# A change to a kernel

A Trainium2 kernel in raw Bass. Each change is traced through the code before it is run; then its result is given, and at the end why.

## The inputs

From the reference program:

~~~python
kernel_name = 'mk_sandwich_d1_jaxref_r8_dd99a0'
~~~

The reference program's inputs, by name, type and shape:

~~~text
L0_attn_hidden_states: float32 [16, 512, 128]
L0_attn_Wq: float32 [128, 1024]
L0_attn_Wk: float32 [128, 256]
L0_attn_Wv: float32 [128, 256]
L0_attn_Wo: float32 [1024, 128]
L0_attn_Wg1: float32 [128, 16]
L0_attn_Wg2: float32 [16, 256]
L0_attn_bg2: float32 [256]
L0_attn_g_norm_weight: float32 [64]
L0_ffn_router_w: float32 [8, 128]
L0_ffn_router_b: float32 [8]
L0_ffn_gate_w: float32 [8, 512, 128]
L0_ffn_up_w: float32 [8, 512, 128]
L0_ffn_down_w: float32 [8, 128, 512]
~~~

## The kernel

This version passes the check below. Parts that the changes do not touch are left out, as marked.

~~~python
from contextlib import ExitStack
import numpy as np
import concourse.bass as bass
from concourse import mybir
P = 128
F32 = mybir.dt.float32
U32 = mybir.dt.uint32
I32 = mybir.dt.int32
BF16 = mybir.dt.bfloat16
ALU = mybir.AluOpType
ACT = mybir.ActivationFunctionType
LOG_EXP = "natural_log_exp_and_others"
SILU = "silu_and_others"
AX = mybir.AxisListType.X
D = 64
C = 64
HID = 128
LOW = 16
PAIRS = 2
R = 4
E = 8
FF = 512
FB = FF // P
ROWS = 256
# ... lines 25 to 28 left out
C_IDENT, C_MASK, C_TRI, C_IOTA = 0, 128, 192, 320
# ... lines 30 to 35 left out
DEEP = 4
ACT_TILES = 6
C_BG = C_PAD + PAD_ROWS
# ... lines 39 to 45 stand in the diff
    NT = L // P
    T = S * L
    CAP = T + ROWS
    TILES = 2 * T // ROWS + E
    TC = T // P // TJ
    ctx = ExitStack()
    with ctx:
        def sb(name, shape, dt=F32):
            return ctx.enter_context(nc.sbuf_tensor(name, shape, dt))
        def ps(name, shape):
            return ctx.enter_context(nc.psum_tensor(name, shape, F32))
        def sem(name):
            return ctx.enter_context(nc.semaphore(name))
        xs_dram = nc.dram_tensor("expert_rows", (E * CAP + ROWS, XW), F32).ap()
        ys_dram = nc.dram_tensor("expert_out", (2 * T + ROWS, HID), F32).ap()
        x1_dram = nc.dram_tensor("after_attention", (T, HID), F32).ap()
        cst = sb("cst", [P, C_END])
        wq_sb = sb("wq_sb", [P, PAIRS, R, P])
        wk_sb = sb("wk_sb", [P, PAIRS, P])
        wv_sb = sb("wv_sb", [P, 2 * PAIRS * D])
        wo_sb = sb("wo_sb", [P, PAIRS * R, HID])
# ... lines 67 to 71 left out
        wdown_sb = sb("wdown_sb", [P, E, FB, HID])
        ident = cst[:, C_IDENT:C_IDENT + P]
        causal = cst[:, C_MASK:C_MASK + C]
        iota8 = cst[:, C_IOTA:C_IOTA + E]
# ... lines 76 to 81 stand in the diff
        tri = sb("tri", [P, P], BF16)
        ones = sb("ones", [P, P], BF16)
# ... lines 84 to 88 left out
        xnT = sb("xnT", [P, L])
        arena = sb("arena", [P, TC, TJ, HID])
        flat = arena[:].rearrange("p n j h -> p (n j h)")
        def gate_view(n):
            return flat[:, n * PAIRS * L:(n + 1) * PAIRS * L].rearrange("p (a l) -> p a l", a=PAIRS)
# ... lines 94 to 106 stand in the diff
        rs = sb("rs", [P, 2, 8])
        last_rows = flat[:, 0:2 * NT * XW].rearrange("p (k t w) -> p k t w", k=2, t=NT)
        on = flat[:, 6 * PAIRS * L:6 * PAIRS * L + 8 * P].rearrange("p (b k v) -> p b k v", b=2, k=4)
        oT = sb("oT", [P, 2, PAIRS * R, 2, C])
# ... lines 111 to 123 left out
        both = sb("both", [P, NT, E], BF16)
# ... lines 125 to 142 left out
        end_i = sb("end_i", [P, E], U32)
        xt = sb("xt", [P, 2, XW])
        tail_next = sb("tail_next", [P, 2, 2])
# ... lines 146 to 152 stand in the diff
        tln = sb("tln", [P, 2, TJ])
        trs = sb("trs", [P, DEEP, TJ])
        tmr = sb("tmr", [P, 2, TJ])
        toff = sb("toff", [P, DEEP, TJ])
# ... lines 157 to 166 stand in the diff
        pW = ps("pW", [P, 512])
        eight = [pA[0][:].rearrange("p a c -> p (a c)"), pA[1][:].rearrange("p a c -> p (a c)"), pJ[0][:], pJ[1][:],
                 pW[:], pT[:], pO[0][:].rearrange("p k v -> p (k v)"), pO[1][:].rearrange("p k v -> p (k v)")]
# ... lines 170 to 177 stand in the diff
            return b if b is not None and b < PAIRS * R else None
        def gate_bank(j, p):
            return pO[p][:].rearrange("p k v -> p (k v)") if at_start(j) else pJ[0][:]
        def state_turn(n):
            c = n // 2 - 1 if n % 2 == 0 and n >= 2 else None
            return c
# ... lines 184 to 202 left out
        kv_in = sem("kv_in")
        q_in = sem("q_in")
        rest_in = sem("rest_in")
# ... lines 206 to 212 stand in the diff
        xr_in = sem("xr_in")
        x1_out = sem("x1_out")
        xn_stat = sem("xn_stat")
        xn_rstd = sem("xn_rstd")
        xn_lnv = sem("xn_lnv")
        xn_ready = sem("xn_ready")
# ... lines 219 to 234 left out
        k_ready = sem("k_ready")
        v_psum = sem("v_psum")
        v_ready = sem("v_ready")
        q_psum = sem("q_psum")
        q_ready = sem("q_ready")
        kJ_psum = sem("kJ_psum")
        kJ_ready = sem("kJ_ready")
        upd_psum = sem("upd_psum")
        raw_ready = sem("raw_ready")
        mid_ready = sem("mid_ready")
        a_psum = sem("a_psum")
        a_ready = sem("a_ready")
# ... lines 247 to 251 left out
        on_ready = sem("on_ready")
        ot_psum = sem("ot_psum")
        ot_ready = sem("ot_ready")
# ... lines 255 to 311 left out
        def at_start(j):
            return isinstance(j, int) and j == 0
        def settle(eng):
            eng.sem_inc(settled, 1)
# ... lines 316 to 319 left out
        def wide(ap, *shape):
            return ap.to_broadcast(list(shape))
# ... lines 322 to 326 left out
        def _(sp):
# ... lines 328 to 330 left out
            sp.dma_start(wq_sb[:], wq).then_inc(q_in, 16)
# ... lines 332 to 396 left out
            for n in range(TC):
                sp.dma_start(ya[n], ysum[0, n]).then_inc(a_in[n], 16)
# ... lines 399 to 402 left out
            for n in range(TC):
# ... lines 404 to 407 left out
                sp.dma_start(ob[n], ya[n]).then_inc(c_out, 16)
            sp.wait_ge(c_out, TC * 16)
        @block.tensor
        def _(pe):
            mm, tr = nc.tensor.matmul, nc.tensor.transpose
            def norm_transposes(j, routed=False):
# ... lines 414 to 416 left out
                for t in range(NT):
                    last = tr(pW[:, t * P:(t + 1) * P], xn[:, t, :], ident)
                last.then_inc(xnT_psum, 1)
# ... lines 420 to 422 left out
            def gate_logits(j, p):
                if p == 0:
                    pe.wait_ge(xnT_ready, j + 1)
                elif not at_start(j):
                    pe.wait_ge(relz_ready, j * 2 + 1)
                mm(gate_bank(j, p), w12_sb[:, p, :], xnT[:], start=True, stop=True).then_inc(z_psum, 1)
            def project_keys(j, routed=False):
                if not at_start(j):
                    pe.wait_ge(relz_ready, j * 2 + 2)
                if not at_start(j):
                    pe.wait_ge(an_ready, j * NT - 2)
                for p in range(PAIRS):
                    if p == 1 and routed:
                        pe.wait_ge(base_ready, FIRST + j - 1)
                    mm(pJ[p][:], wk_sb[:, p, :], xnT[:], start=True, stop=True).then_inc(k_psum, 1)
            def project_values(j):
                if not at_start(j):
                    pe.wait_ge(a_ready, j * NC)
                for g in range(NT // 2):
                    for t in range(2):
# ... lines 443 to 489 stand in the diff
                if c >= 2:
                    pe.wait_ge(on_ready, i * NC + c - 1)
                else:
# ... lines 493 to 505 stand in the diff
                if c > 0:
                    pe.wait_ge(ot_ready, i * NC + c)
                for k in range(4):
                    last = tr(pT[:, k * P:(k + 1) * P], on[:, c % 2, k, :], ident)
                last.then_inc(ot_psum, 1)
            def merge_heads(i, t, more):
                pe.wait_ge(ot_ready, i * NC + 2 * t + 2)
                if t == 1 and more:
                    pe.wait_ge(relz_ready, i * 2 + 4)
                elif t == 2:
                    pe.wait_ge(an_ready, i * NT + 1)
                elif t == 3:
                    pe.wait_ge(an_ready, i * NT + 3)
                elif t == 0 and more:
                    pe.wait_ge(xnT_ready, i + 2)
                elif t == 0:
                    pe.wait_ge(an_ready, i * NT)
                for b in range(PAIRS * R):
                    last = mm(merge_bank[t], oT[:, t % 2, b, :, :].rearrange("p a c -> p (a c)"), wo_sb[:, b, :],
                              start=(b == 0), stop=(b == PAIRS * R - 1))
# ... lines 526 to 537 stand in the diff
                    if c > 0:
                        out_transposes(i, c - 1)
                    if more and c in (2, 3):
# ... lines 541 to 547 left out
            def router_transposes(i, n, rows, tiles=WHOLE):
                pe.wait_ge(x1n_ready, FIRST + i * NT + tiles[-1] + 1)
                for t in tiles:
                    last = tr(pJ[1][:, t * P:(t + 1) * P], rows[:, 0, t, 0:HID], ident)
                last.then_inc(x1nT_psum, 1)
            def logits(n, tiles=WHOLE):
                pe.wait_ge(x1nT_ready, FIRST + n + 1)
                for t in tiles:
                    last = mm(pJ[1][:, t * E:(t + 1) * E], x1nT[:, t, :], rw_sb, start=True, stop=True)
                last.then_inc(logit_psum, 1)
            def ranks(n, tiles=WHOLE):
                pe.wait_ge(both_ready, n + 1)
                for t in tiles:
# ... lines 561 to 563 left out
                    mm(o, tri[:], both[:, t, :], start=(t == tiles[0]), stop=True)
                for u in tiles:
                    last = mm(pJ[1][:, NT * E:(NT + 1) * E], ones[:], both[:, u, :],
                              start=(u == tiles[0]), stop=(u == tiles[-1]))
                last.then_inc(rank_psum, 1)
            def keep_busy(count, bank):
                for n in range(count):
                    mm(bank[:, 0:256], blank[:, 0:P], blank[:], start=True, stop=True)
            pe.wait_ge(blank_made, 1)
            keep_busy(20, pJ[1])
            pe.wait_ge(first_in, 16 * len(FIRST_W))
            gate_weights()
            keep_busy(4, pJ[1])
            norm_transposes(0)
            keep_busy(6, pJ[1])
            pe.wait_ge(w12_ready, 1)
            gate_logits(0, 0)
            gate_logits(0, 1)
            pe.wait_ge(kv_in, 16 * len(KV_W))
            project_keys(0)
# ... lines 584 to 592 stand in the diff
                chunks(i, True, routed)
# ... lines 594 to 602 stand in the diff
            chunks(S - 1, False, True)
            pe.wait_ge(base_ready, FIRST + S - 1)
            router_transposes(S - 1, S - 1, last_rows, HALVES[0])
# ... lines 606 to 613 left out
            def rows_transposed(t):
                pe.wait_ge(xt_in, t * 16 + 16)
                for k in range(2):
                    last = tr(pT[:, k * P:(k + 1) * P], xt[:, k, 0:HID], ident)
                last.then_inc(xt_psum, 1)
            pe.wait_ge(tail_in, 16 * len(BIG))
            pe.wait_ge(counts_ready, 1)
            bank = [pA[0][:].rearrange("p a c -> p (a c)"), pA[1][:].rearrange("p a c -> p (a c)"),
# ... lines 622 to 625 left out
            for e in range(E):
                with pe.Fori(0 if e == 0 else ends[e - 1], ends[e]) as t:
                    pe.wait_ge(xt_ready, t + 1)
                    for f in range(FB):
                        pe.wait_ge(h_ready, FIRST + t * FB)
# ... lines 631 to 635 left out
                    for f in range(FB):
                        pe.wait_ge(h_ready, FIRST + t * FB + f + 1)
                        for k in range(2):
                            last = mm(ybank[k], hT[:, f, k * P:(k + 1) * P], wdown_sb[:, e, f, :],
                                      start=(f == 0), stop=(f == FB - 1))
                    last.then_inc(y_psum, 1)
            halves = [slice(0, W // 2), slice(W // 2, W)]
            def lower_experts(n):
                pe.wait_ge(a_in[n], 16)
                if n == 0:
                    pe.wait_ge(h_ready, FIRST + ends[E - 1] * FB)
# ... lines 647 to 668 left out
        def _(act):
# ... lines 670 to 677 left out
            def norm_T(j):
                act.wait_ge(xnT_psum, j + 1)
                a(xnT[:], pW[:], ACT.Copy).then_inc(xnT_ready, 1)
# ... lines 681 to 703 left out
            def key_decays(j, p):
                act.wait_ge(rel_ready, j * 2 + p + 1)
                a(shrink[:, p, :], rel[:, p, :], ACT.Exp, scale=1.0 / GATE_NORMALIZER).then_inc(decay_ready, 1)
            def query_decays(j, p):
                a(grow[:, p, :], rel[:, p, :], ACT.Exp, scale=-1.0 / GATE_NORMALIZER).then_inc(decay_ready, 1)
            def steps_of(j):
                act.wait_ge(steplog_ready, j + 1)
                a(step[:, :, 0:NC - 1], step_log[:, :, 0:NC - 1], ACT.Exp,
                  scale=-1.0 / GATE_NORMALIZER).then_inc(step_ready, 1)
            def values(j, groups=range(NT // 2)):
                for g in groups:
                    act.wait_ge(v_psum, j * 2 + g + 1)
# ... lines 716 to 731 stand in the diff
                a(sq[:, c % 2, :], pO[c % 2][:].rearrange("p k v -> p (k v)"), ACT.Square)\
                    .then_inc(sq_ready, 1)
            def head_scale(i, c):
                act.wait_ge(ss_ready, i * NC + c + 1)
                a(lnss[:, c % 2, :], ss[:, c % 2, :], ACT.Ln, scale=1.0 / D, bias=eps(C_EPS_HEAD))\
# ... lines 737 to 739 left out
            def out_T(i, c):
                act.wait_ge(ot_psum, i * NC + c + 1)
                a(oT[:, (c // 2) % 2, :, c % 2, :], pT[:].rearrange("p (b c) -> p b c", c=C), ACT.Copy,
                  scale=gn_sb[:, 0:1]).then_inc(ot_ready, 1)
# ... lines 744 to 791 left out
            def router_T(n, tiles=WHOLE):
                act.wait_ge(x1nT_psum, n + 1)
                a(x1nT[:, tiles[0]:tiles[-1] + 1, :].rearrange("p t j -> p (t j)"),
                  pJ[1][:, tiles[0] * P:(tiles[-1] + 1) * P], ACT.Copy).then_inc(x1nT_ready, 1)
# ... lines 796 to 848 left out
            a(xtT[:], pT[:, 0:ROWS], ACT.Copy).then_inc(xt_ready, 1)
            def tile(t):
                for f in range(FB):
                    act.wait_ge(up_psum, t * FB + f + 1)
                    act.wait_ge(h_ready, FIRST + t * FB)
                    a(sil[:, f, :], bank[f][:, 0:ROWS], ACT.Silu).then_inc(silu_ready, 1)
                act.wait_ge(xt_psum, FIRST + t + 2)
                a(xtT[:], pT[:, 0:ROWS], ACT.Copy).then_inc(xt_ready, 1)
# ... lines 857 to 859 left out
                for k in range(2):
                    a(y[:, k, :], pO[k][:, 0, :], ACT.Copy, scale=tail[:, k, 0:1]).then_inc(y_ready, 1)
# ... lines 862 to 886 left out
        def _(dve):
# ... lines 888 to 898 left out
            def gate_scan(j, p):
                dve.wait_ge(gate_ready, j * 2 + p + 1)
                v.tensor_tensor_scan(run[:, p, :], in_chunk[:], relz[:, p, :], 0.0, ALU.mult, ALU.add)\
                    .then_inc(run_ready, 1)
            def gate_steps(j):
                dve.wait_ge(rel_ready, j * 2 + 2)
                mid = C // 2 - 1
                rn = run[:].rearrange("p a (n c) -> p a n c", c=C)
                ln = rel[:].rearrange("p a (n c) -> p a n c", c=C)
                v.tensor_tensor(step_log[:, :, 0:NC - 1], ln[:, :, 0:NC - 1, C - 1], rn[:, :, 1:NC, mid], ALU.add)\
                    .then_inc(steplog_ready, 1)
            def keys(j):
# ... lines 911 to 923 stand in the diff
                v.scalar_tensor_tensor(
                    out=qT[:, b // R, :, b % R, :], in0=four[b % 4].rearrange("p (n c) -> p n c", c=C),
                    scalar=0.0, in1=grow[:, b // R, :].rearrange("p (n c) -> p n c", c=C),
# ... lines 927 to 943 stand in the diff
                    if query_turn(n) is not None:
                        query(j, query_turn(n))
                    if state_turn(n) is not None:
                        state(j, state_turn(n))
# ... lines 948 to 958 stand in the diff
                    .then_inc(ss_ready, 1)
                if c + 2 < NC:
                    mask(i, c + 2)
                if last and c == NC - 1:
                    last_norm(i, HALVES[0])
                dve.wait_ge(rs_ready, i * NC + c + 1)
                v.tensor_tensor(
                    on[:, c % 2, :, :].rearrange("p k (h d) -> p (k h) d", d=D),
                    pO[c % 2][:].rearrange("p k (h d) -> p (k h) d", d=D),
                    wide(rs[:, c % 2, :].unsqueeze(2), P, 8, D), ALU.mult).then_inc(on_ready, 1)
# ... lines 969 to 978 left out
            def merged_apply(i, t):
                dve.wait_ge(w_rstd, i * NT + t + 1)
                dve.wait_ge(x1_ready, FIRST + i * NT)
                v.tensor_scalar(an[:, t, :], merge_bank[t], mv[:, 1, t, 0:1], rstd[:, 1, t:t + 1],
                                ALU.subtract, ALU.mult).then_inc(an_ready, 1)
            def chunks(i, more, routed):
# ... lines 985 to 988 left out
                for c in range(NC):
# ... lines 990 to 1008 left out
                    if more and c == 7:
                        dve.wait_ge(mid_ready, i * (NC - 1) + NC - 1)
# ... lines 1011 to 1027 left out
            def last_residual(t):
# ... lines 1029 to 1033 left out
                v.tensor_tensor(x1[:, t, :], an[:, t, :], xr[:, t, :], ALU.add).then_inc(x1_ready, 1)
            def last_norm(n, tiles):
                dve.wait_ge(r_rstd, n + 1)
                for t in tiles:
                    v.tensor_scalar(last_rows[:, 0, t, 0:HID], x1[:, t, :], mv[:, 2, t, 0:1], rstd[:, 2, t:t + 1],
                                    ALU.subtract, ALU.mult).then_inc(x1n_ready, 1)
            def choose(i, n, tiles=WHOLE):
# ... lines 1041 to 1043 left out
                v.tensor_tensor(logit[:, part, :],
                                pJ[1][:, tiles[0] * E:(tiles[-1] + 1) * E].rearrange("p (t e) -> p t e", e=E),
                                wide(rb_sb.unsqueeze(1), P, m, E), ALU.add).then_inc(logit_ready, 1)
# ... lines 1047 to 1058 left out
                for k in range(2):
                    v.tensor_tensor(pick[:, k, part, :], wide(iota8.unsqueeze(1), P, m, E),
                                    wide(top_f[:, part, k:k + 1], P, m, E), ALU.is_equal).then_inc(pick_ready, 1)
# ... lines 1062 to 1067 left out
            def weigh(n, rows, tiles=WHOLE):
                part = slice(tiles[0], tiles[-1] + 1)
                dve.wait_ge(ediff_ready, n + 1)
                v.tensor_scalar(den[:, part], ediff[:, part], 1.0, None, ALU.add).then_inc(den_ready, 1)
# ... lines 1072 to 1074 left out
                v.tensor_tensor(gts[:, 1, part], gts[:, 0, part], ediff[:, part], ALU.mult).then_inc(g2_ready, 1)
# ... lines 1076 to 1080 left out
                v.tensor_copy(rows[:, :, part, HID], gts[:, :, part]).then_inc(tail_ready, 1)
            def next_goals(n):
                dve.wait_ge(tail_ready, n * 2 + 2)
                v.tensor_scalar(goal[:], goal[:], float(L), None, ALU.add).then_inc(goal_ready, 1)
            def places(n, rows_at, tiles=WHOLE):
# ... lines 1086 to 1089 left out
                v.tensor_tensor(place[:, part, :],
                                pJ[1][:, tiles[0] * E:(tiles[-1] + 1) * E].rearrange("p (t e) -> p t e", e=E),
                                wide(base[:].unsqueeze(1), P, m, E), ALU.add).then_inc(place_ready, 1)
                dve.wait_ge(place_ready, n + 1)
                v.tensor_tensor(base[:], base[:], pJ[1][:, NT * E:(NT + 1) * E], ALU.add).then_inc(base_ready, 1)
                v.tensor_tensor(placed[:, :, part, :], pick[:, :, part, :],
                                wide(place[:, part, :].unsqueeze(1), P, 2, m, E), ALU.mult).then_inc(placed_ready, 1)
                dve.wait_ge(placed_ready, n + 1)
                v.tensor_reduce(rowf[:, :, part], placed[:, :, part, :], AX, ALU.add).then_inc(rowf_ready, 1)
# ... lines 1099 to 1102 left out
            v.tensor_scalar(nbg2_sb[:], bg2_sb, -1.0, None, ALU.mult).then_inc(nbg2_made, 1)
            dve.wait_ge(xn_rstd, 1)
            for t in range(NT):
                v.tensor_scalar(xn[:, t, :], xa[:, t, :], mv[:, 0, t, 0:1], rstd[:, 0, t:t + 1],
                                ALU.subtract, ALU.mult).then_inc(xn_ready, 1)
            dve.wait_ge(w12_psum, 1)
            v.tensor_copy(w12_sb[:].rearrange("k p j -> k (p j)"), pT[:, 0:PAIRS * P]).then_inc(w12_ready, 1)
            v.tensor_copy(tri[:], cst[:, C_TRI:C_TRI + P]).then_inc(const_made, 1)
            v.memset(ones[:], 1.0).then_inc(const_made, 1)
            v.tensor_copy(base[:], cst[:, C_BASE:C_BASE + E]).then_inc(const_made, 1)
            v.tensor_copy(goal[:].rearrange("p k t -> p (k t)"), cst[:, C_GOAL:C_GOAL + 8]).then_inc(const_made, 1)
            dve.wait_ge(zeros_made, 1)
            v.tensor_copy(zeros[:].bitcast(U32)[:, :, HID + 1], cst[:, C_PAD:C_PAD + PAD_ROWS]).then_inc(const_made, 1)
            dve.wait_ge(scan_made, 2)
            mid = C // 2 - 1
            for p in range(PAIRS):
                dve.wait_ge(lz_ready, p + 1)
                dve.wait_ge(relz_ready, p + 1)
                v.tensor_tensor(relz[:, p, :], relz[:, p, :], absz[:, p, :], ALU.add).then_inc(gate_ready, 1)
                gate_scan(0, p)
                dve.wait_ge(run_ready, p + 1)
                r3 = run[:, p, :].rearrange("p (n c) -> p n c", c=C)
# ... lines 1125 to 1131 stand in the diff
            def turn(i, routed):
                chunks(i, True, routed)
                keys(i + 1)
# ... lines 1135 to 1170 left out
            with dve.Fori(0, total) as t:
                for f in range(FB):
                    dve.wait_ge(silu_ready, t * FB + f + 1)
# ... lines 1174 to 1183 left out
            def row_stats(n):
                for half in range(2):
                    dve.wait_ge(c_sum, 2 * n + half + 1)
# ... lines 1187 to 1193 left out
            def normalise(n):
                dve.wait_ge(c_rstd, n + 1)
                dve.wait_ge(c_norm, n * ACT_TILES + ACT_TILES - NT)
                for j in range(ACT_TILES, TJ):
                    v.tensor_scalar(ya[n][:, j * HID:(j + 1) * HID], sum_of(n, j), tmv[:, n % DEEP, j, 0:1],
                                    trs[:, n % DEEP, j:j + 1], ALU.subtract, ALU.mult).then_inc(c_norm_v, 1)
# ... lines 1200 to 1208 left out
            for half in (1, 0):
                cols = slice(half * W // 2, half * W // 2 + W // 2)
                dve.wait_ge(c_norm, n * ACT_TILES + (ACT_TILES - NT if half else ACT_TILES))
                dve.wait_ge(c_norm_v, (n + 1) * (TJ - ACT_TILES))
                v.tensor_tensor(ya[n][:, cols], ya[n][:, cols], rest[:, cols], ALU.add).then_inc(c_last, 1)
        @block.gpsimd
        def _(pool):
            g = nc.gpsimd
            def norm_apply(j):
# ... lines 1218 to 1222 left out
                for t in range(NT):
                    g.tensor_scalar(xn[:, t, :], xa[:, t, :], mv[:, 0, t, 0:1], rstd[:, 0, t:t + 1],
                                    ALU.subtract, ALU.mult).then_inc(xn_ready, 1)
            def gate_sum(j, p):
# ... lines 1227 to 1230 left out
                g.tensor_tensor(relz[:, p, :], relz[:, p, :], absz[:, p, :], ALU.add).then_inc(gate_ready, 1)
            def gate_relative(j, p):
                pool.wait_ge(run_ready, j * 2 + p + 1)
                settle(pool)
                if not at_start(j):
                    pool.wait_ge(decay_ready, j * 4 - 2 + 2 * p)
                    settle(pool)
                mid = C // 2 - 1
                r3 = run[:, p, :].rearrange("p (n c) -> p n c", c=C)
                g.tensor_tensor(rel[:, p, :].rearrange("p (n c) -> p n c", c=C), r3,
                                wide(r3[:, :, mid:mid + 1], P, NC, C), ALU.subtract).then_inc(rel_ready, 1)
            def router_norm(i):
                pool.wait_ge(r_rstd, i + 1)
                settle(pool)
                for t in range(NT):
                    g.tensor_scalar(x1n[:, 0, t, 0:HID], x1[:, t, :], mv[:, 2, t, 0:1], rstd[:, 2, t:t + 1],
                                    ALU.subtract, ALU.mult).then_inc(x1n_ready, 1)
# ... lines 1248 to 1258 stand in the diff
                pool.wait_ge(an_ready, i * NT + t + 1)
                settle(pool)
# ... lines 1261 to 1267 left out
                g.tensor_tensor(x1[:, t, :], an[:, t, :], xr[:, t, :], ALU.add).then_inc(x1_ready, 1)
# ... lines 1269 to 1274 left out
            def scatter(i):
# ... lines 1276 to 1279 left out
                for t in range(NT):
                    for k in range(2):
                        g.indirect_dma_start(out=xs_dram, in_=x1n[:, k, t, :], in_offset=None,
                                             out_offset=bass.IndirectOffsetOnAxis(ap=rowi[:, k, t:t + 1], axis=0))\
                            .then_inc(scattered, 16)
            def scatter_last(n, tiles):
# ... lines 1286 to 1291 left out
                for t in tiles:
                    for k in range(2):
                        g.indirect_dma_start(out=xs_dram, in_=last_rows[:, k, t, :], in_offset=None,
                                             out_offset=bass.IndirectOffsetOnAxis(ap=last_rowi[:, k, t:t + 1], axis=0))\
# ... lines 1296 to 1299 left out
            g.memset(blank[:], 0.0).then_inc(blank_made, 1)
            g.memset(in_chunk[:], 1.0).then_inc(scan_made, 1)
# ... lines 1302 to 1308 stand in the diff
            def turn(i, routed, more):
                if more:
                    norm_apply(i + 1)
                if routed:
# ... lines 1313 to 1347 left out
            def offsets(n):
# ... lines 1349 to 1357 left out
                g.tensor_scalar(toff[:, n % DEEP, :], tmr[:, n % 2, :], -1.0, None, ALU.mult).then_inc(c_off, 1)
            def residuals(n):
                for half in (1, 0):
                    cols = slice(half * W // 2, half * W // 2 + W // 2)
                    pool.wait_ge(c_norm, n * ACT_TILES + (ACT_TILES - NT if half else ACT_TILES))
# ... lines 1363 to 1375 left out
def kernel(**inputs):
    import concourse.bacc as _bacc
    from concourse.bass_utils import run_bass_kernel_spmd as _run
    g = {n.removeprefix("L0_"): np.asarray(a) for n, a in inputs.items()}
    x = np.ascontiguousarray(g["attn_hidden_states"])
    cap = x.shape[0] * x.shape[1] + ROWS
    c = np.zeros((P, C_END), np.float32)
    c[:, C_IDENT:C_IDENT + P] = np.eye(P)
    c[:, C_MASK:C_MASK + C] = np.tile(np.triu(np.ones((C, C))), (2, 1))
    c[:, C_TRI:C_TRI + P] = np.triu(np.ones((P, P)), 1)
    c[:, C_IOTA:C_IOTA + E] = np.arange(E)
    c[:, C_EPS_HEAD] = D * NORM_EPS
    c[:, C_EPS_LN] = LN_EPS
    c[:, C_BASE:C_BASE + E] = np.arange(E) * cap
    c[:, C_ONES:C_ONES + E] = 1
    tokens = x.shape[0] * x.shape[1]
    c[:, C_GOAL:C_GOAL + 8] = np.arange(P)[:, None] + np.tile(np.arange(4) * P, 2)
    c[:, C_PAD:C_PAD + PAD_ROWS] = 2 * tokens + np.arange(P * PAD_ROWS).reshape(P, PAD_ROWS) % ROWS
# ... lines 1394 to 1399 stand in the diff
        "wq": g["attn_Wq"].reshape(HID, PAIRS, 2, R, D).transpose(0, 1, 3, 2, 4).reshape(HID, PAIRS, R, P),
        "wk": g["attn_Wk"].reshape(HID, PAIRS, P),
        "wv": g["attn_Wv"],
        "wo": g["attn_Wo"].reshape(PAIRS, 2, R, D, HID).transpose(1, 3, 0, 2, 4).reshape(P, PAIRS * R, HID),
        "wg": np.concatenate([g["attn_Wg1"].T, g["attn_Wg2"]], axis=1),
        "wgate": g["ffn_gate_w"].transpose(2, 0, 1),
        "wup": g["ffn_up_w"].transpose(2, 0, 1),
        "wdown": g["ffn_down_w"].reshape(E, HID, FB, P).transpose(3, 0, 2, 1),
        "consts": c,
    }
    arrays = {n: np.ascontiguousarray(a) for n, a in arrays.items()}
# ... lines 1411 to 1416 left out
~~~

## The check

Each version is built for the chip and then run in the instruction-level simulator with its race detector on. The run must end, and the outputs must be finite and agree with the reference within bounds. A version can fail by a data race, a semaphore race, a deadlock, NaN or inf, wrong values, a read of memory that it has not written, or a refusal by the build. The simulator fills memory that was never written with NaN and refuses most reads of bytes that still belong to an earlier tile.

## Change 1, to the kernel above

~~~diff
--- before.py
+++ after.py
@@ -39,7 +39,8 @@
 C_GN = C_BG + PAIRS
 C_RW = C_GN + 1
 C_RB = C_RW + E
-C_END = C_RB + E
+C_HALF = C_RB + E
+C_END = C_HALF + 2
 def build(nc, x, wq, wk, wv, wo, wg, wgate, wup, wdown, consts, out):
     S, L, _ = x.shape
     NC = L // C
@@ -76,6 +77,7 @@
         bg2_sb = cst[:, C_BG:C_BG + PAIRS]
         gn_sb = cst[:, C_GN:C_GN + 1]
         rw_sb = cst[:, C_RW:C_RW + E]
+        own_half = cst[:, C_HALF:C_HALF + 2]
         rb_sb = cst[:, C_RB:C_RB + E]
         ones_row = cst[:, C_ONES:C_ONES + E]
         in_chunk = sb("in_chunk", [P, L])
@@ -94,13 +96,14 @@
         absz, relz, run, rel, grow, shrink = (gate_view(n) for n in range(6))
         step_log = sb("step_log", [P, PAIRS, NC])
         step = sb("step", [P, PAIRS, NC])
+        own_step = sb("own_step", [P, PAIRS, NC, 2])
         qT = sb("qT", [P, PAIRS, NC, R, C])
-        kT = sb("kT", [P, PAIRS, NC, P])
-        kJ = sb("kJ", [P, NC, PAIRS, P])
-        vJ = sb("vJ", [P, NC, PAIRS, P])
-        S_raw = sb("S_raw", [P, 2, PAIRS, P])
+        kT = sb("kT", [P, NC, PAIRS, C])
+        kJ = sb("kJ", [P, NC, P])
+        vJ = sb("vJ", [P, NC, 2, P])
+        S_raw = sb("S_raw", [P, 2, PAIRS, D])
         S_mid = sb("S_mid", [P, NC, PAIRS, P])
-        aT = sb("aT", [P, 2, PAIRS, R * C])
+        aT = sb("aT", [P, 2, 2, R * C])
         sq = sb("sq", [P, 2, 512])
         ss = sb("ss", [P, 2, 8])
         lnss = sb("lnss", [P, 2, 8])
@@ -146,7 +149,7 @@
         tail = sb("tail", [P, 2, 2])
         xtT = sb("xtT", [P, ROWS])
         y = sb("y", [P, 2, HID])
-        sil = kJ[:].rearrange("p n a j -> p (n a j)")[:, 0:FB * ROWS].rearrange("p (f n) -> p f n", f=FB)
+        sil = kJ[:].rearrange("p n j -> p (n j)").rearrange("p (f n) -> p f n", f=FB)
         hT = vJ[:].rearrange("p n a j -> p (n a j)")[:, 0:FB * ROWS].rearrange("p (f n) -> p f n", f=FB)
         tst = sb("tst", [P, 2, TJ, 6])
         tmv = sb("tmv", [P, DEEP, TJ, 2])
@@ -157,10 +160,11 @@
         W = TJ * HID
         def pieces(*homes):
             return [home[:, k * W:(k + 1) * W] for home in homes for k in range(home.shape[1] // W)]
-        ya = pieces(qT[:].rearrange("p a n r c -> p (a n r c)"), kT[:].rearrange("p a n j -> p (a n j)"),
-                    S_mid[:].rearrange("p n a j -> p (n a j)"))
+        ya = pieces(qT[:].rearrange("p a n r c -> p (a n r c)"), kT[:].rearrange("p n a j -> p (n a j)"),
+                    aT[:].rearrange("p n a j -> p (n a j)"), S_mid[:].rearrange("p n a j -> p (n a j)"))
         yb = pieces(wgate_sb[:].rearrange("p e f -> p (e f)"), wup_sb[:].rearrange("p e f -> p (e f)"))
-        pA = [ps(f"pA{n}", [P, PAIRS, R * C]) for n in range(2)]
+        pS = ps("pA", [P, 2, PAIRS * R * C])
+        pA = [pS[:, n, :].rearrange("p (a c) -> p a c", a=PAIRS) for n in range(2)]
         pO = [ps(f"pO{n}", [P, 4, P]) for n in range(2)]
         pJ = [ps(f"pJ{n}", [P, 512]) for n in range(2)]
         pT = ps("pT", [P, 512])
@@ -170,8 +174,9 @@
         def sum_of(n, j):
             return eight[n % DEEP * 2 + j // NT][:, j % NT * HID:(j % NT + 1) * HID]
         four = [pA[0][:].rearrange("p a c -> p (a c)"), pA[1][:].rearrange("p a c -> p (a c)"), pJ[0][:], pJ[1][:]]
-        key_bank = [pO[0][:].rearrange("p k v -> p (k v)"), pO[1][:].rearrange("p k v -> p (k v)"), pT[:]]
-        key_bank.append(pJ[0][:])
+        key_bank = [pO[0][:].rearrange("p k v -> p (k v)"), pO[1][:].rearrange("p k v -> p (k v)")]
+        state_bank = [pT[:], pO[0][:].rearrange("p k v -> p (k v)")]
+        UPTO = [4, NC - 1]
         merge_bank = [pW[:, 0:HID], pJ[0][:, 0:HID], pW[:, 0:HID], pW[:, 0:HID]]
         def query_turn(n):
             b = n if n < 2 else 1 + n // 2 if n % 2 else None
@@ -206,7 +211,7 @@
         nbg2_made = sem("nbg2_made")
         scan_made = sem("scan_made")
         blank_made = sem("blank_made")
-        kT_zero = sem("kT_zero")
+        own_ready = sem("own_ready")
         zeros_made = sem("zeros_made")
         const_made = sem("const_made")
         xa_in = sem("xa_in")
@@ -443,47 +448,47 @@
                         last = mm(pA[g][:, t, :], xnT[:, (2 * g + t) * P:(2 * g + t + 1) * P], wv_sb[:],
                                   start=True, stop=True)
                     last.then_inc(v_psum, 1)
-            def key_transposes(j, groups):
-                for p in range(PAIRS):
-                    pe.wait_ge(k_ready, j * 4 + 2 * p + 2)
-                    for g in groups:
-                        if p == 0 and g < 3 and not at_start(j):
-                            pe.wait_ge(*((on_ready, j * NC), (on_ready, j * NC), (ot_ready, j * NC))[g])
-                        for c in range(2 * g, min(2 * g + 2, NC - 1)):
-                            last = tr(key_bank[g][:, ((c % 2) * 2 + p) * P:((c % 2) * 2 + p + 1) * P],
-                                      kT[:, p, c, :], ident)
-                        if p == PAIRS - 1:
-                            last.then_inc(kJ_psum, 1)
-            def project_queries_and_states(j, turns=range(2 * PAIRS * R)):
-                for n in turns:
-                    b = query_turn(n)
-                    if b is not None:
-                        if b < 2:
-                            pe.wait_ge(v_ready, j * 8 + 4 * b + 4)
-                        elif b < 4:
-                            pe.wait_ge(k_ready, j * 4 + 2 * b - 2)
-                            if b == 2:
-                                pe.wait_ge(kJ_ready, j * 4 + 4)
-                        else:
-                            pe.wait_ge(q_ready, j * 8 + b - 3)
-                        mm(four[b % 4][:], wq_sb[:, b // R, b % R, :], xnT[:],
-                           start=True, stop=True).then_inc(q_psum, 1)
-                    c = state_turn(n)
-                    if c is not None:
-                        pe.wait_ge(kJ_ready, j * 4 + (4 if c < 2 else c // 2 + 1))
-                        if c >= 2:
-                            pe.wait_ge(raw_ready, j * (NC - 1) + c - 1)
-                        for p in range(PAIRS):
-                            last = mm(pO[c % 2][:, p, :], kJ[:, c, p, :], vJ[:, c, p, :], start=True, stop=True)
+            def key_transposes(j):
+                pe.wait_ge(k_ready, j * 2 + 2)
+                for c in range(NC - 1):
+                    last = tr(key_bank[c // 4][:, c % 4 * P:(c % 4 + 1) * P],
+                              kT[:, c, :, :].rearrange("p a c -> p (a c)"), ident)
+                    if c + 1 in UPTO:
+                        last.then_inc(kJ_psum, 1)
+            def project_queries(j, turns=range(PAIRS * R)):
+                for b in turns:
+                    if b < 2:
+                        pe.wait_ge(v_ready, j * 8 + 4 * b + 4)
+                    elif b < 4:
+                        pe.wait_ge(k_ready, j * 2 + b - 1)
+                    else:
+                        pe.wait_ge(q_ready, j * 8 + b - 3)
+                    mm(four[b % 4][:], wq_sb[:, b // R, b % R, :], xnT[:],
+                       start=True, stop=True).then_inc(q_psum, 1)
+                    if b == 1:
+                        state_updates(j)
+            def state_updates(j):
+                for c in range(NC - 1):
+                    if c in (0, UPTO[0]):
+                        pe.wait_ge(kJ_ready, j * 2 + 1 + (c > 0))
+                        settle(pe)
+                    for h in range(2):
+                        last = mm(state_bank[c // 4][h * D:(h + 1) * D, c % 4 * P:(c % 4 + 1) * P],
+                                  kJ[:, c, h * D:(h + 1) * D], vJ[:, c, h, :], start=True, stop=True)
+                    if c + 1 in UPTO:
                         last.then_inc(upd_psum, 1)
             def scores(i, c):
                 if c >= 2:
-                    pe.wait_ge(a_ready, i * NC + c - 1)
-                for p in range(PAIRS):
-                    if c < 2:
-                        pe.wait_ge(q_ready, i * 8 + (8 if p == 1 else 5 + c))
-                    last = mm(pA[c % 2][:, p, :], kT[:, p, c, :],
-                              qT[:, p, c, :, :].rearrange("p r c -> p (r c)"), start=True, stop=True)
+                    pe.wait_ge(a_ready, i * NC + c)
+                else:
+                    pe.wait_ge(q_ready, i * 8 + 8)
+                settle(pe)
+                for n in (c, c + 1):
+                    for p in range(PAIRS):
+                        for h in range(2):
+                            rows = slice(h * D, h * D + D)
+                            last = mm(pS[p * C:(p + 1) * C, h, n % 2 * R * C:(n % 2 + 1) * R * C], kT[rows, n, p, :],
+                                      qT[rows, p, n, :, :].rearrange("p r c -> p (r c)"), start=True, stop=True)
                 last.then_inc(a_psum, 1)
             def outputs(i, c):
                 pe.wait_ge(a_ready, i * NC + c + 1)
@@ -493,13 +498,17 @@
                     pe.wait_ge(raw_ready, i * (NC - 1) + NC - 1)
                 if c > 0:
                     pe.wait_ge(mid_ready, i * (NC - 1) + c)
+                o = pO[c % 2][:].rearrange("t (p g) (h v) -> t g h p v", p=PAIRS, h=2)
+                for h in range(2):
+                    for g in range(2):
+                        last = mm(o[:, g, h, :, :], aT[:, c % 2, h, g * P:(g + 1) * P], vJ[:, c, h, :],
+                                  start=(h == 0 and g == 0), stop=(c == 0), skip_group_check=True)
                 for p in range(PAIRS):
-                    for h in range(2):
-                        o = pO[c % 2][:, 2 * p + h, :]
-                        last = mm(o, aT[:, c % 2, p, h * P:(h + 1) * P], vJ[:, c, p, :], start=True, stop=(c == 0))
+                    for g in range(2):
                         if c > 0:
-                            last = mm(o, qT[:, p, c, 2 * h:2 * h + 2, :].rearrange("p r c -> p (r c)"),
-                                      S_mid[:, c, p, :], start=False, stop=True)
+                            last = mm(pO[c % 2][:, 2 * p + g, :],
+                                      qT[:, p, c, 2 * g:2 * g + 2, :].rearrange("p r c -> p (r c)"),
+                                      S_mid[:, c, p, :], start=False, stop=True, skip_group_check=True)
                 last.then_inc(o_psum, 1)
             def out_transposes(i, c):
                 pe.wait_ge(on_ready, i * NC + c + 1)
@@ -526,12 +535,11 @@
                 last.then_inc(w_psum, 1)
             def chunks(i, more, routed):
                 scores(i, 0)
-                scores(i, 1)
                 for c in range(NC):
                     outputs(i, c)
                     if more and c == 2:
                         norm_transposes(i + 1, routed)
-                    if c + 2 < NC:
+                    if c % 2 == 0 and c + 2 < NC:
                         scores(i, c + 2)
                     if c in (3, 5, 7):
                         merge_heads(i, (c - 3) // 2, more)
@@ -584,9 +592,9 @@
             project_values(0)
             keep_busy(24, pW)
             pe.wait_ge(q_in, 16)
-            project_queries_and_states(0, range(0, 1))
-            key_transposes(0, range(NC // 2))
-            project_queries_and_states(0, range(1, 2 * PAIRS * R))
+            project_queries(0, range(0, 1))
+            key_transposes(0)
+            project_queries(0, range(1, PAIRS * R))
             pe.wait_ge(rest_in, 16 * len(REST_W))
             pe.wait_ge(const_made, 5)
             def turn(i, routed):
@@ -594,9 +602,9 @@
                 project_keys(i + 1, routed)
                 out_transposes(i, NC - 1)
                 project_values(i + 1)
-                key_transposes(i + 1, range(NC // 2))
+                key_transposes(i + 1)
                 merge_heads(i, NT - 1, True)
-                project_queries_and_states(i + 1)
+                project_queries(i + 1)
             turn(0, False)
             with pe.Fori(1, S - 1) as i:
                 turn(i, True)
@@ -716,16 +724,16 @@
                     tiles = vJ[:, 4 * g:4 * g + 4, :, :].rearrange("p (t o) q d -> p t o q d", o=2)
                     for odd in range(2):
                         came = slice(odd * C, odd * C + C)
-                        for half in range(2):
-                            goes = slice(half * D, half * D + D)
-                            a(tiles[goes, :, odd, :, half * D:half * D + D],
-                              pA[g][came, :, :].rearrange("p t (q h d) -> p t q h d", h=2, d=D)[:, :, :, half, :],
+                        for p in range(PAIRS):
+                            goes = slice(p * C, p * C + C)
+                            a(tiles[goes, :, odd, :, p * D:p * D + D],
+                              pA[g][came, :, :].rearrange("p t (q h d) -> p t q h d", h=2, d=D)[:, :, p, :, :],
                               ACT.Copy).then_inc(v_ready, 1)
             def keys(j):
-                for g in range(NC // 2):
-                    act.wait_ge(kJ_psum, j * 4 + g + 1)
-                    n = min(2, NC - 1 - 2 * g)
-                    a(kJ[:, 2 * g:2 * g + n, :, :].rearrange("p c q j -> p (c q j)"), key_bank[g][:, 0:n * 2 * P],
+                for g in range(2):
+                    act.wait_ge(kJ_psum, j * 2 + g + 1)
+                    n = UPTO[g] - 4 * g
+                    a(kJ[:, 4 * g:4 * g + n, :].rearrange("p c j -> p (c j)"), key_bank[g][:, 0:n * P],
                       ACT.Copy).then_inc(kJ_ready, 1)
             def squares(i, c):
                 act.wait_ge(o_psum, i * NC + c + 1)
@@ -911,13 +919,10 @@
                 for p in range(PAIRS):
                     dve.wait_ge(decay_ready, j * 4 + 2 * p + 1)
                     dve.wait_ge(k_psum, j * 2 + p + 1)
-                    for half in range(2):
-                        rows = slice(half * D, half * D + D)
-                        v.scalar_tensor_tensor(
-                            out=kT[rows, p, :, half * C:half * C + C],
-                            in0=pJ[p][rows, :].rearrange("p (n c) -> p n c", c=C), scalar=0.0,
-                            in1=shrink[rows, p, :].rearrange("p (n c) -> p n c", c=C),
-                            op0=ALU.max, op1=ALU.mult).then_inc(k_ready, 1)
+                    v.scalar_tensor_tensor(
+                        out=kT[:, :, p, :], in0=pJ[p][:].rearrange("p (n c) -> p n c", c=C), scalar=0.0,
+                        in1=shrink[:, p, :].rearrange("p (n c) -> p n c", c=C),
+                        op0=ALU.max, op1=ALU.mult).then_inc(k_ready, 1)
             def query(j, b):
                 dve.wait_ge(decay_ready, j * 4 + 4)
                 dve.wait_ge(q_psum, j * 8 + b + 1)
@@ -927,17 +932,18 @@
                     op0=ALU.max, op1=ALU.mult).then_inc(q_ready, 1)
             def state(j, c):
                 dve.wait_ge(step_ready, j + 1)
-                dve.wait_ge(upd_psum, j * (NC - 1) + c + 1)
+                dve.wait_ge(upd_psum, j * 2 + c // 4 + 1)
+                came = state_bank[c // 4][:, c % 4 * P:(c % 4 + 1) * P].rearrange("p (a v) -> p a v", a=PAIRS)
                 if c >= 2:
                     dve.wait_ge(mid_ready, j * (NC - 1) + c - 1)
                 if c == 0:
-                    v.tensor_copy(S_raw[:, 0, :, :], pO[0][:, 0:PAIRS, :]).then_inc(raw_ready, 1)
+                    v.tensor_copy(S_raw[:, 0, :, :], came).then_inc(raw_ready, 1)
                 else:
                     dve.wait_ge(raw_ready, j * (NC - 1) + c)
                     for p in range(PAIRS):
                         ins = v.scalar_tensor_tensor(
                             out=S_raw[:, c % 2, p, :], in0=S_raw[:, (c - 1) % 2, p, :],
-                            scalar=step[:, p, c - 1:c], in1=pO[c % 2][:, p, :], op0=ALU.mult, op1=ALU.add)
+                            scalar=step[:, p, c - 1:c], in1=came[:, p, :], op0=ALU.mult, op1=ALU.add)
                     ins.then_inc(raw_ready, 1)
             def queries_and_states(j, merging):
                 for n in range(2 * PAIRS * R):
@@ -948,11 +954,12 @@
                     if n == 1 and merging is not None:
                         merged(merging, NT - 1)
             def mask(i, c):
-                dve.wait_ge(a_psum, i * NC + c + 1)
+                dve.wait_ge(a_psum, i * (NC // 2) + c // 2 + 1)
+                half = slice(c % 2 * R * C, (c % 2 + 1) * R * C)
                 v.tensor_tensor(
-                    aT[:, c % 2, :, :].rearrange("p a (r c) -> p (a r) c", c=C),
-                    pA[c % 2][:].rearrange("p a (r c) -> p (a r) c", c=C),
-                    wide(causal.unsqueeze(1), P, PAIRS * R, C), ALU.mult).then_inc(a_ready, 1)
+                    aT[:, c % 2, :, :].rearrange("p h (r c) -> p h r c", c=C),
+                    pS[:, :, half].rearrange("p h (r c) -> p h r c", c=C),
+                    wide(causal.unsqueeze(1).unsqueeze(1), P, 2, R, C), ALU.mult).then_inc(a_ready, 1)
             def head_norm(i, c, last=False):
                 dve.wait_ge(sq_ready, i * NC + c + 1)
                 v.tensor_reduce(ss[:, c % 2, :], sq[:, c % 2, :].rearrange("p (n d) -> p n d", d=D), AX, ALU.add)\
@@ -1125,7 +1132,6 @@
                 v.tensor_tensor(rel[:, p, :].rearrange("p (n c) -> p n c", c=C), r3,
                                 wide(r3[:, :, mid:mid + 1], P, NC, C), ALU.subtract).then_inc(rel_ready, 1)
             gate_steps(0)
-            dve.wait_ge(kT_zero, 1)
             keys(0)
             queries_and_states(0, None)
             dve.wait_ge(rest_in, 16 * len(REST_W))
@@ -1248,11 +1254,18 @@
             def mids(j, merging=None):
                 pool.wait_ge(step_ready, j + 1)
                 settle(pool)
+                g.tensor_tensor(own_step[:, :, 0:NC - 1, :], wide(step[:, :, 0:NC - 1].unsqueeze(3), P, PAIRS, NC - 1, 2),
+                                wide(own_half.unsqueeze(1).unsqueeze(1), P, PAIRS, NC - 1, 2), ALU.mult)\
+                    .then_inc(own_ready, 1)
+                pool.wait_ge(own_ready, j + 1)
+                settle(pool)
                 for c in range(NC - 1):
                     pool.wait_ge(raw_ready, j * (NC - 1) + c + 1)
                     settle(pool)
-                    g.tensor_tensor(S_mid[:, c + 1, :, :], S_raw[:, c % 2, :, :],
-                                    wide(step[:, :, c:c + 1], P, PAIRS, P), ALU.mult).then_inc(mid_ready, 1)
+                    g.tensor_tensor(S_mid[:, c + 1, :, :].rearrange("p a (h v) -> p a h v", h=2),
+                                    wide(S_raw[:, c % 2, :, :].unsqueeze(2), P, PAIRS, 2, D),
+                                    wide(own_step[:, :, c, :].unsqueeze(3), P, PAIRS, 2, D), ALU.mult)\
+                        .then_inc(mid_ready, 1)
                     if c == 1 and merging is not None:
                         residual(merging, NT - 1)
             def residual(i, t):
@@ -1302,7 +1315,6 @@
             pool.wait_ge(scan_made, 1)
             settle(pool)
             g.memset(in_chunk[:].rearrange("p (n c) -> p n c", c=C)[:, :, 0:1], 0.0).then_inc(scan_made, 1)
-            g.memset(kT[:], 0.0).then_inc(kT_zero, 1)
             g.memset(vJ[:], 0.0).then_inc(vJ_zero, 1)
             g.memset(zeros[:], 0.0).then_inc(zeros_made, 1)
             mids(0)
@@ -1394,6 +1406,7 @@
     c[:, C_BG:C_BG + PAIRS] = g["attn_bg2"].reshape(PAIRS, P).T
     c[:, C_GN] = np.concatenate([g["attn_g_norm_weight"]] * 2)
     c[:, C_RW:C_RW + E] = g["ffn_router_w"].T
+    c[:, C_HALF:C_HALF + 2] = np.repeat(np.eye(2), D, axis=0)
     c[:, C_RB:C_RB + E] = g["ffn_router_b"].reshape(1, E)
     arrays = {
         "x": x,
~~~

### Trace

1. Hunks, in order.
 - `C_HALF`: two constant columns, filled at the end with `np.repeat(np.eye(2), D, axis=0)`; view `own_half`.
 - SBUF: new `own_step`; `kT` [P,8,2,64], `kJ` [P,8,128], `vJ` [P,8,2,128], `S_raw` [P,2,2,64], `aT` [P,2,2,256]; `sil` and `ya` re-cut.
 - PSUM: the `pA` pair becomes one `pS` [P,2,512]; `key_bank` is now two banks, with new `state_bank` and `UPTO`.
 - Semaphores: `kT_zero` goes, `own_ready` comes; per-batch counts of `k_ready`, `kJ_psum`, `kJ_ready`, `upd_psum`, `a_psum` change.
 - PE: `key_transposes`, `project_queries`, `state_updates`, `scores`, `outputs`, `chunks`.
 - ACT: `values`, `keys`. DVE: `keys`, `state`, `mask`. Pool: `mids`, one memset dropped.

2. Sizes. L=512, NC=8, NT=4, TJ=8, W=1024. `pS` is 4096 bytes per partition, two banks; pO, pJ, pT and pW add six, so eight banks as before. `ya`: qT 4096 columns (4 pieces), kT 1024 (1), aT 1024 (1), S_mid 2048 (2): 8, the old 4+2+2. `sil` needs 4*256 = 1024 columns and `kJ` has 8*128 = 1024. SBUF use falls.

3. Layout of keys and scores. `kT` holds partitions (h,dk), free (chunk,pair,token). Each score matmul takes `kT[rows, n, p, :]` (K=64 at row h*64) and writes `pS[p*C:(p+1)*C, h, ...]`. Could two row tiles write one bank? Under the Trainium skill's PSUM page that would be a collision. Row tile h goes only to bank h; p selects different column partitions. The row tiles never share a bank. The largest column end is 512, inside the bank. `start=True` clears bits only, and no score accumulates.

4. Mask. `aT` partitions are (p,key), columns (h,r,query). `causal` is triu tiled twice along partitions, so key<=query holds in each half. Operands have three free dims: 2, 4, 64. Only one input is PSUM; it spans two banks, and the skill says one instruction may read several banks.

5. Score/mask counts. `a_psum` rises 4 per batch. `mask` waits `i*4 + c//2 + 1`: c=0,1 need 1, c=2,3 need 2, c=7 needs 4. PE `scores(2)` waits `a_ready` i*8+2, so both halves have been read before being overwritten. Does it cycle? PE: scores(0), outputs(0), scores(2), outputs(1), outputs(2), scores(4). scores(4) needs mask(3), issued in head_norm(1) after outputs(1). scores(6), after outputs(4), needs mask(5) from head_norm(3). Masks 0 and 1 sit in lines left out (985-988); head_norm(c) issues only c+2 and `outputs(1)` needs count 2, so they must come ahead of the loop's first norm. No cycle appears.

6. Reuse of `aT[c%2]`: mask(c+2) follows `dve.wait_ge(sq_ready, i*NC+c+1)`, which follows `o_psum` from outputs(c). Ordered.

7. First scores of a batch wait `q_ready` i*8+8, so every query bank in `pS` has been read. kT is covered by PE's earlier `k_ready` wait of j*2+2, vJ by `v_ready` j*8+8 at b=1 (4 increments per g, two groups).

8. `key_transposes` dropped its `on_ready` waits. Can it overwrite pO while DVE reads chunk 6 or 7? In `turn`, `out_transposes(i, NC - 1)` runs earlier on PE and waits `on_ready` i*8+8, which covers both banks; ACT's squares precede that through `sq_ready`. For batch 0, pO held the gate logits; `k_ready` 2 needs `decay_ready` 3, downstream of the gate chain. Closed.

9. `state_updates` writes pT for c=0..3. At batch i+1, pT last held out_transposes(i,7), read by ACT. `merge_heads(i, NT-1)` sits between and waits `ot_ready` i*8+8. In batch 0 pT held w12, and `w12_ready` was awaited. c=4..6 write pO[0] after `kJ_ready` j*2+2, when ACT has emptied it. Next writers of both banks: `outputs(i,0)` waits `raw_ready` i*7+7, and out_transposes comes later still. The removed PE wait on `raw_ready` guarded a two-bank ring that no longer exists.

10. Query banks: b=2 waits `k_ready` j*2+1 (pJ[0] read by keys p=0), b=3 waits j*2+2. The removed `kJ_ready` wait protected pJ[0] as a key bank, a role it no longer has. Two increments per batch match.

11. `upd_psum`: increments at c=3 and c=6; `state` waits j*2+1 for c<4 and j*2+2 for c=4..6. DVE order q0,q1,s0,q2,...; PE issues all updates straight after b=1, before b=2. s2 needs mid 1 from Pool, whose residual at c=1 needs `merged(merging, 3)`, already done at n=1. It runs through.

12. Values of the state. The transpose gives kJ [(p,tok),(h,dk)]; with `vJ[:, c, h, :]` block diagonal by p, the product at rows h*64 is [dk,(p,v)]. ACT writes `tiles[goes, ..., p*D:...]` from `[:, :, p, :, :]`, shape [64,2,2,64] on both sides. The off-diagonals stay zero from the kept `vJ` memset. The product agrees with `came` split into (a,v).

13. `mids`: `own_step` = step times own_half, 2x7x2. S_mid [(h,dk), a, h', v] is nonzero only for h=h', which is the needed block diagonal. `pool.wait_ge(own_ready, j + 1)` with settle orders it. Overwriting at j+1 follows step_ready; DVE waits `mid_ready` i*7+7 at c=7. Who loads `cst` columns C_HALF is in lines left out; the array is built to C_END, and gate constants from the same tensor are used long before.

14. `outputs`. Only h=0,g=0 has start; it clears the whole bank over four quadrants. The other three (h,g) find clear bits and overwrite; together they cover all 512 columns, so the S_mid matmuls with start=False add. Result block 2p+g, columns (h,v), equals the old arrangement. The output AP is [P,2,64] against a moving [P,128]: 128 elements each, strided and inside one bank. A builder shape check on this is not visible.

15. `settle(pe)` increments `settled`; no printed line waits on it, so no wait can be met wrongly. Removing the kT memset is sound, since `keys` writes every element of kT.

16. Weighing: no fault was found. The riskiest accesses are the unguarded-looking pO and pT reuse, closed by `pe.wait_ge(on_ready, i * NC + c + 1)` in out_transposes and by merge_heads' `ot_ready` wait, and the single-start accumulation in pO, closed by the whole-bank clear. The forecast is that the version should pass; what remains is the builder's view of the 3-D matmul output.

Verdict before the run: it passes the check (chance of passing: 83 in 100).

### Result

The version passed the check. It also gave the right result on a Trainium2 chip.

## Why change 1 passed

A near version failed with a data race:

~~~text
RaceCondition: Serialization hazard (Pool instruction with Q7 core 0 reading SBUF partitions 64-79 then Pool instruction with Q7 core 4 reading SBUF partitions 64-79): the earlier instruction is Pool instruction #25 and engine Pool is only synchronized with Pool instructions through #21 when the current instruction issues; two Q7 cores both reading, or both writing, the same 16 SBUF partitions at the same time can corrupt data and hang the Pool engine (seen on trn2 hardware). Make the Pool engine wait for the earlier instruction's completion before it issues the current one.
Earlier instruction:
[cut]
~~~

From that version to this one (the hunks that bear on the fault; 3 others are left out):

~~~diff
--- before.py
+++ after.py
@@ -77,4 +78,5 @@
         gn_sb = cst[:, C_GN:C_GN + 1]
         rw_sb = cst[:, C_RW:C_RW + E]
+        own_half = cst[:, C_HALF:C_HALF + 2]
         rb_sb = cst[:, C_RB:C_RB + E]
         ones_row = cst[:, C_ONES:C_ONES + E]
@@ -95,4 +97,5 @@
         step_log = sb("step_log", [P, PAIRS, NC])
         step = sb("step", [P, PAIRS, NC])
+        own_step = sb("own_step", [P, PAIRS, NC, 2])
         qT = sb("qT", [P, PAIRS, NC, R, C])
         kT = sb("kT", [P, NC, PAIRS, C])
@@ -209,5 +212,5 @@
         scan_made = sem("scan_made")
         blank_made = sem("blank_made")
-        S_zero = sem("S_zero")
+        own_ready = sem("own_ready")
         zeros_made = sem("zeros_made")
         const_made = sem("const_made")
@@ -1250,12 +1255,16 @@
                 pool.wait_ge(step_ready, j + 1)
                 settle(pool)
+                g.tensor_tensor(own_step[:, :, 0:NC - 1, :], wide(step[:, :, 0:NC - 1].unsqueeze(3), P, PAIRS, NC - 1, 2),
+                                wide(own_half.unsqueeze(1).unsqueeze(1), P, PAIRS, NC - 1, 2), ALU.mult)\
+                    .then_inc(own_ready, 1)
+                pool.wait_ge(own_ready, j + 1)
+                settle(pool)
                 for c in range(NC - 1):
                     pool.wait_ge(raw_ready, j * (NC - 1) + c + 1)
                     settle(pool)
-                    for h in range(2):
-                        rows = slice(h * D, h * D + D)
-                        last = g.tensor_tensor(S_mid[rows, c + 1, :, rows], S_raw[rows, c % 2, :, :],
-                                               wide(step[rows, :, c:c + 1], D, PAIRS, D), ALU.mult)
-                    last.then_inc(mid_ready, 1)
+                    g.tensor_tensor(S_mid[:, c + 1, :, :].rearrange("p a (h v) -> p a h v", h=2),
+                                    wide(S_raw[:, c % 2, :, :].unsqueeze(2), P, PAIRS, 2, D),
+                                    wide(own_step[:, :, c, :].unsqueeze(3), P, PAIRS, 2, D), ALU.mult)\
+                        .then_inc(mid_ready, 1)
                     if c == 1 and merging is not None:
                         residual(merging, NT - 1)
@@ -1307,9 +1316,6 @@
             settle(pool)
             g.memset(in_chunk[:].rearrange("p (n c) -> p n c", c=C)[:, :, 0:1], 0.0).then_inc(scan_made, 1)
-            g.memset(S_mid[:], 0.0).then_inc(S_zero, 1)
             g.memset(vJ[:], 0.0).then_inc(vJ_zero, 1)
             g.memset(zeros[:], 0.0).then_inc(zeros_made, 1)
-            pool.wait_ge(S_zero, 1)
-            settle(pool)
             mids(0)
             def turn(i, routed, more):
@@ -1401,4 +1407,5 @@
     c[:, C_GN] = np.concatenate([g["attn_g_norm_weight"]] * 2)
     c[:, C_RW:C_RW + E] = g["ffn_router_w"].T
+    c[:, C_HALF:C_HALF + 2] = np.repeat(np.eye(2), D, axis=0)
     c[:, C_RB:C_RB + E] = g["ffn_router_b"].reshape(1, E)
     arrays = {
~~~

The riskiest place is `mids` on Pool. The new `S_mid` is block diagonal by head half, and the near version built it with `rows = slice(h * D, h * D + D)`, so its second instruction started at partition 64. Pool cores count from the operand's start, so core 0 served partitions 64-79. In any instruction starting at 0 over 128 partitions, core 4 serves them. The message gives exactly that pair of cores, with Pool synchronized only through #21 when the later instruction issued, although the earlier one was #25. The message's listing of the two instructions is cut, but the h=1 product is the Pool instruction in the diff whose operands start at 64, and the repair removes it; the later one has core 4 on partitions 64-79, as a full-width Pool operation does. The deciding rule comes from the message; the Trainium skill adds that consecutive Pool instructions are no barrier between cores.

This version keeps full width: `g.tensor_tensor(S_mid[:, c + 1, :, :]...` reads `S_raw[:, c % 2, :, :]` and `own_step[:, :, c, :]`. `own_half` (ones in one half of the partitions per column, from `np.repeat(np.eye(2), D, axis=0)`) makes the zeros by multiplication, so the memset of `S_mid` can go. Every operand there starts at 0, so core k keeps the same 16 partitions, as in the original `mids`. `pool.wait_ge(own_ready, j + 1)` also orders the new product before its readers.

The trace in hindsight. The forecast was right. Step 13 came nearest the deciding place: it closed the values and the `own_ready` order of `mids`, but never asked which partition each Pool operand starts at, which is what the near version got wrong. Step 16 named the pO and pT reuse and the single-start accumulation as riskiest instead. Step 5 rested on left-out lines for masks 0 and 1, and step 13 for the load of `cst`. The result settles the doubt over the strided matmul output, since the build accepted it, along with those two left-out places; the chip run also gave the right result.

To carry over. When a change makes a Pool instruction work on half the partitions, check where each operand starts: a start at 64 puts core 0 on partitions that core 4 serves in a full-width instruction, so where both cores read, or both write, those partitions, the two need a completion wait or an explicit drain between them, or full-width operands.
